# First layer's layer-norm statistics: combination, root and shift moved from the vector engine to GpSimd

A Trainium2 kernel in raw Bass, reviewed for correctness before it was run.

## The reference

~~~python
import numpy as np
import jax
import jax.numpy as jnp
def _softmax(x, axis=-1):
    return jax.nn.softmax(x, axis=axis)
def _gelu(x):
    return jax.nn.gelu(x, approximate=True)
def _silu(x):
    return jax.nn.silu(x)
def _sigmoid(x):
    return jax.nn.sigmoid(x)
def _layernorm(x, axis=-1, eps=1e-05):
    m = jnp.mean(x, axis=axis, keepdims=True)
    v = jnp.var(x, axis=axis, keepdims=True)
    return (x - m) / jnp.sqrt(v + eps)
def _scatter_add(tgt, idx, src, axis=0):
    return tgt.at[idx].add(src)
def _segment_sum(src, seg, n):
    return jax.ops.segment_sum(src, seg, n)
kernel_name = 'mk_adj_preln_d4_adj_r2_816b52'
def setup_inputs(seed: int=0):
    np.random.seed(seed)
    _w = jnp.asarray
    def _rec_inputs():
        import jax
        import jax.numpy as jnp
        _gk = jax.random.key(seed)
        x = -0.0003929 + 0.9999 * jax.random.normal(jax.random.fold_in(_gk, 1), (128, 64, 128), jnp.float32)
        _a = jax.random.bernoulli(jax.random.fold_in(_gk, 2), 0.0625, (64, 64))
        _a = jnp.logical_or(_a, jnp.swapaxes(_a, -1, -2))
        _a = jnp.logical_or(_a, jnp.eye(64, dtype=bool))
        _af = _a.astype(jnp.float32)
        _af = _af * jax.random.uniform(jax.random.fold_in(_gk, 3), (64, 64), jnp.float32, 0.05, 1)
        adj = _af
        return (x, adj)
    x, adj = _rec_inputs()
    def _L0_gnn_setup():
        import jax, jax.numpy as jnp
        import numpy as np
        EPS = 1e-05
        def _batchnorm(x, gamma, beta):
            mu = jnp.mean(x, axis=0)
            var = jnp.var(x, axis=0)
            return (x - mu) * jax.lax.rsqrt(var + EPS) * gamma + beta
        key = jax.random.key(seed)
        ks = jax.random.split(key, 4)
        b, n, d, h, o = (32, 1024, 128, 256, 128)
        features = jax.random.normal(ks[0], (b, n, d), dtype=jnp.float32)
        A = jax.random.uniform(ks[1], (n, n), dtype=jnp.float32)
        lim1 = float(np.sqrt(6.0 / (d + h)))
        W1 = jax.random.uniform(ks[2], (h, d), minval=-lim1, maxval=lim1, dtype=jnp.float32)
        b1 = jnp.zeros((h,), jnp.float32)
        lim2 = float(np.sqrt(6.0 / (h + o)))
        W2 = jax.random.uniform(ks[3], (o, h), minval=-lim2, maxval=lim2, dtype=jnp.float32)
        b2 = jnp.zeros((o,), jnp.float32)
        g1 = jnp.ones((h,), jnp.float32)
        be1 = jnp.zeros((h,), jnp.float32)
        g2 = jnp.ones((o,), jnp.float32)
        be2 = jnp.zeros((o,), jnp.float32)
        return {'features': features, 'A': A, 'W1': W1, 'b1': b1, 'g1': g1, 'be1': be1, 'W2': W2, 'b2': b2, 'g2': g2, 'be2': be2}
    _L0_gnn_all = _L0_gnn_setup()
    _L0_gnn_in = {k: v for k, v in _L0_gnn_all.items() if k in ('W1', 'b1', 'g1', 'be1', 'W2', 'b2', 'g2', 'be2')}
    del _L0_gnn_all
    def _L1_gnn_setup():
        import jax, jax.numpy as jnp
        import numpy as np
        B, T, D, H = (64, 1024, 128, 128)
        MAX_SKIP = 4
        def _lstm_last(Wih, Whh, bih, bhh, xs):
            N, _, Hd = xs.shape
            bias = bih + bhh
            def step(carry, x_t):
                h, c = carry
                g = x_t @ Wih.T + h @ Whh.T + bias
                i, f, gg, o = jnp.split(g, 4, axis=-1)
                c = jax.nn.sigmoid(f) * c + jax.nn.sigmoid(i) * jnp.tanh(gg)
                h = jax.nn.sigmoid(o) * jnp.tanh(c)
                return ((h, c), None)
            init = (jnp.zeros((N, Hd), xs.dtype), jnp.zeros((N, Hd), xs.dtype))
            (h_last, _), _ = jax.lax.scan(step, init, jnp.swapaxes(xs, 0, 1))
            return h_last
        key = jax.random.key(seed)
        ks = jax.random.split(key, 8)
        s = 0.05
        x = jax.random.normal(ks[0], (B, T, D), jnp.float32)
        adj = jax.random.uniform(ks[1], (T, T), jnp.float32) / T
        Wg0 = jax.random.normal(ks[2], (D, H), jnp.float32) * s
        bg0 = jnp.zeros((H,), jnp.float32)
        Wg1 = jax.random.normal(ks[3], (H, H), jnp.float32) * s
        bg1 = jnp.zeros((H,), jnp.float32)
        Wih = jax.random.normal(ks[4], (MAX_SKIP, 4 * H, H), jnp.float32) * s
        Whh = jax.random.normal(ks[5], (MAX_SKIP, 4 * H, H), jnp.float32) * s
        bih = jax.random.normal(ks[6], (MAX_SKIP, 4 * H), jnp.float32) * s
        bhh = jax.random.normal(ks[7], (MAX_SKIP, 4 * H), jnp.float32) * s
        return dict(x=x, adj=adj, Wg0=Wg0, bg0=bg0, Wg1=Wg1, bg1=bg1, Wih=Wih, Whh=Whh, bih=bih, bhh=bhh)
    _L1_gnn_all = _L1_gnn_setup()
    _L1_gnn_in = {k: v for k, v in _L1_gnn_all.items() if k in ('Wg0', 'bg0', 'Wg1', 'bg1', 'Wih', 'Whh', 'bih', 'bhh')}
    del _L1_gnn_all
    def _L2_gnn_setup():
        import jax, jax.numpy as jnp
        import numpy as np
        B, N, D_IN, HID, D_OUT = (64, 512, 128, 128, 128)
        key = jax.random.key(seed)
        kf, ka, kw1, kw2 = jax.random.split(key, 4)
        features = jax.random.normal(kf, (B, N, D_IN), dtype=jnp.float32)
        A = jax.random.uniform(ka, (N, N), dtype=jnp.float32)
        A = 0.5 * (A + A.T)
        lim1 = float(np.sqrt(6.0 / (D_IN + HID)))
        lim2 = float(np.sqrt(6.0 / (HID + D_OUT)))
        W1 = jax.random.uniform(kw1, (D_IN, HID), minval=-lim1, maxval=lim1, dtype=jnp.float32)
        b1 = jnp.zeros((HID,), jnp.float32)
        W2 = jax.random.uniform(kw2, (HID, D_OUT), minval=-lim2, maxval=lim2, dtype=jnp.float32)
        b2 = jnp.zeros((D_OUT,), jnp.float32)
        return {'features': features, 'A': A, 'W1': W1, 'b1': b1, 'W2': W2, 'b2': b2}
    _L2_gnn_all = _L2_gnn_setup()
    _L2_gnn_in = {k: v for k, v in _L2_gnn_all.items() if k in ('W1', 'b1', 'W2', 'b2')}
    del _L2_gnn_all
    def _L3_gnn_setup():
        import jax, jax.numpy as jnp
        import numpy as np
        N = 2048
        NFEAT, NHID, NCLASS = (128, 256, 128)
        B = 4
        def _slconv(x, adj, S, W):
            support = jnp.einsum('bnf,fh->bnh', x, W)
            weighting = adj * S
            return jnp.einsum('nm,bmh->bnh', weighting, support)
        key = jax.random.key(seed)
        ks = jax.random.split(key, 6)
        x = jax.random.normal(ks[0], (B, N, NFEAT), dtype=jnp.float32)
        adj = jax.random.uniform(ks[1], (N, N), dtype=jnp.float32)
        S = jnp.ones((N, N), dtype=jnp.float32)
        W1 = jax.random.normal(ks[2], (NFEAT, NHID), dtype=jnp.float32) / np.sqrt(NFEAT)
        W2 = jax.random.normal(ks[3], (NHID, 2 * NHID), dtype=jnp.float32) / np.sqrt(NHID)
        W3 = jax.random.normal(ks[4], (2 * NHID, NCLASS), dtype=jnp.float32) / np.sqrt(2 * NHID)
        return {'x': x, 'adj': adj, 'S': S, 'W1': W1, 'W2': W2, 'W3': W3}
    _L3_gnn_all = _L3_gnn_setup()
    _L3_gnn_in = {k: v for k, v in _L3_gnn_all.items() if k in ('W1', 'W2', 'W3')}
    del _L3_gnn_all
    return {'x': x, 'adj': adj, 'L0_gnn_W1': _L0_gnn_in['W1'], 'L0_gnn_b1': _L0_gnn_in['b1'], 'L0_gnn_g1': _L0_gnn_in['g1'], 'L0_gnn_be1': _L0_gnn_in['be1'], 'L0_gnn_W2': _L0_gnn_in['W2'], 'L0_gnn_b2': _L0_gnn_in['b2'], 'L0_gnn_g2': _L0_gnn_in['g2'], 'L0_gnn_be2': _L0_gnn_in['be2'], 'L1_gnn_Wg0': _L1_gnn_in['Wg0'], 'L1_gnn_bg0': _L1_gnn_in['bg0'], 'L1_gnn_Wg1': _L1_gnn_in['Wg1'], 'L1_gnn_bg1': _L1_gnn_in['bg1'], 'L1_gnn_Wih': _L1_gnn_in['Wih'], 'L1_gnn_Whh': _L1_gnn_in['Whh'], 'L1_gnn_bih': _L1_gnn_in['bih'], 'L1_gnn_bhh': _L1_gnn_in['bhh'], 'L2_gnn_W1': _L2_gnn_in['W1'], 'L2_gnn_b1': _L2_gnn_in['b1'], 'L2_gnn_W2': _L2_gnn_in['W2'], 'L2_gnn_b2': _L2_gnn_in['b2'], 'L3_gnn_W1': _L3_gnn_in['W1'], 'L3_gnn_W2': _L3_gnn_in['W2'], 'L3_gnn_W3': _L3_gnn_in['W3']}
def reference(x, adj, L0_gnn_W1, L0_gnn_b1, L0_gnn_g1, L0_gnn_be1, L0_gnn_W2, L0_gnn_b2, L0_gnn_g2, L0_gnn_be2, L1_gnn_Wg0, L1_gnn_bg0, L1_gnn_Wg1, L1_gnn_bg1, L1_gnn_Wih, L1_gnn_Whh, L1_gnn_bih, L1_gnn_bhh, L2_gnn_W1, L2_gnn_b1, L2_gnn_W2, L2_gnn_b2, L3_gnn_W1, L3_gnn_W2, L3_gnn_W3):
    import jax
    import jax.numpy as jnp
    def _L0_gnn_ref(features, A, W1, b1, g1, be1, W2, b2, g2, be2):
        import jax, jax.numpy as jnp
        import numpy as np
        EPS = 1e-05
        def _batchnorm(x, gamma, beta):
            mu = jnp.mean(x, axis=0)
            var = jnp.var(x, axis=0)
            return (x - mu) * jax.lax.rsqrt(var + EPS) * gamma + beta
        b, n, d = features.shape
        A_norm = A + jnp.eye(n, dtype=A.dtype)
        deg = jnp.sum(A_norm, axis=0) + jnp.sum(A_norm, axis=1) - jnp.diagonal(A_norm)
        dinv = jax.lax.rsqrt(deg)
        A_hat = A_norm * dinv[:, None] * dinv[None, :]
        agg = jnp.einsum('nm,bmd->bnd', A_hat, features)
        x = agg.reshape(-1, d)
        h = jax.nn.relu(_batchnorm(x @ W1.T + b1, g1, be1))
        out = h @ W2.T + b2
        out = _batchnorm(out, g2, be2)
        return out.reshape(b, n, -1)
    def _L1_gnn_ref(x, adj, Wg0, bg0, Wg1, bg1, Wih, Whh, bih, bhh):
        import jax, jax.numpy as jnp
        import numpy as np
        B, T, D, H = (64, 1024, 128, 128)
        MAX_SKIP = 4
        def _lstm_last(Wih, Whh, bih, bhh, xs):
            N, _, Hd = xs.shape
            bias = bih + bhh
            def step(carry, x_t):
                h, c = carry
                g = x_t @ Wih.T + h @ Whh.T + bias
                i, f, gg, o = jnp.split(g, 4, axis=-1)
                c = jax.nn.sigmoid(f) * c + jax.nn.sigmoid(i) * jnp.tanh(gg)
                h = jax.nn.sigmoid(o) * jnp.tanh(c)
                return ((h, c), None)
            init = (jnp.zeros((N, Hd), xs.dtype), jnp.zeros((N, Hd), xs.dtype))
            (h_last, _), _ = jax.lax.scan(step, init, jnp.swapaxes(xs, 0, 1))
            return h_last
        h = jax.nn.relu(jnp.einsum('ts,bsh->bth', adj, x @ Wg0 + bg0))
        h = jax.nn.relu(jnp.einsum('ts,bsh->bth', adj, h @ Wg1 + bg1))
        Bv, Tv, Hd = h.shape
        for p in range(1, MAX_SKIP + 1):
            nw = Tv // p
            wins = h[:, :nw * p, :].reshape(Bv * nw, p, Hd)
            last = _lstm_last(Wih[p - 1], Whh[p - 1], bih[p - 1], bhh[p - 1], wins)
            idx = jnp.arange(nw) * p + (p - 1)
            h = h.at[:, idx, :].set(last.reshape(Bv, nw, Hd))
        return h
    def _L2_gnn_ref(features, A, W1, b1, W2, b2):
        import jax, jax.numpy as jnp
        import numpy as np
        B, N, D_IN, HID, D_OUT = (64, 512, 128, 128, 128)
        deg = jnp.sum(A, axis=0) + jnp.sum(A, axis=1) - jnp.diagonal(A)
        d_inv_sqrt = jnp.where(deg > 0, jax.lax.rsqrt(deg), 0.0)
        L = jnp.diag(deg) - A
        L_norm = d_inv_sqrt[:, None] * L * d_inv_sqrt[None, :]
        _, U = jnp.linalg.eigh(L_norm)
        agg = jnp.einsum('mn,bnd->bmd', U.T, features)
        h = jax.nn.relu(agg @ W1 + b1)
        out = h @ W2 + b2
        return jnp.einsum('nm,bmd->bnd', U, out)
    def _L3_gnn_ref(x, adj, S, W1, W2, W3):
        import jax, jax.numpy as jnp
        import numpy as np
        N = 2048
        NFEAT, NHID, NCLASS = (128, 256, 128)
        B = 4
        def _slconv(x, adj, S, W):
            support = jnp.einsum('bnf,fh->bnh', x, W)
            weighting = adj * S
            return jnp.einsum('nm,bmh->bnh', weighting, support)
        h = jax.nn.relu(_slconv(x, adj, S, W1))
        h = jax.nn.relu(_slconv(h, adj, S, W2))
        return _slconv(h, adj, S, W3)
    h = jnp.maximum(_layernorm(x, axis=-1), 0.0)
    x = x + _L0_gnn_ref(h, adj, L0_gnn_W1, L0_gnn_b1, L0_gnn_g1, L0_gnn_be1, L0_gnn_W2, L0_gnn_b2, L0_gnn_g2, L0_gnn_be2)
    h = jnp.maximum(_layernorm(x, axis=-1), 0.0)
    x = x + _L1_gnn_ref(h, adj, L1_gnn_Wg0, L1_gnn_bg0, L1_gnn_Wg1, L1_gnn_bg1, L1_gnn_Wih, L1_gnn_Whh, L1_gnn_bih, L1_gnn_bhh)
    h = jnp.maximum(_layernorm(x, axis=-1), 0.0)
    x = x + _L2_gnn_ref(h, adj, L2_gnn_W1, L2_gnn_b1, L2_gnn_W2, L2_gnn_b2)
    h = jnp.maximum(_layernorm(x, axis=-1), 0.0)
    x = x + _L3_gnn_ref(h, adj, adj, L3_gnn_W1, L3_gnn_W2, L3_gnn_W3)
    return x
_drawn_inputs = setup_inputs
def setup_inputs(seed=0):
    import zlib
    import numpy as np
    out = dict(_drawn_inputs(seed))
    spreads = {'L0_gnn_b1': (0.0, 0.8),
     'L0_gnn_g1': (1.0, 0.2),
     'L0_gnn_be1': (0.0, 0.347),
     'L0_gnn_b2': (0.0, 0.8),
     'L0_gnn_g2': (1.0, 0.2),
     'L0_gnn_be2': (0.0, 0.1),
     'L1_gnn_bg0': (0.0, 0.542),
     'L1_gnn_bg1': (0.0, 0.729),
     'L2_gnn_b1': (0.0, 0.555),
     'L2_gnn_b2': (0.0, 0.4)}
    factors = {'L1_gnn_Whh': 8.0, 'L1_gnn_bih': 7.466, 'L1_gnn_bhh': 8.0}
    for name, (base, spread) in spreads.items():
        noise = np.random.default_rng([zlib.crc32(name.encode()), seed]).standard_normal(out[name].shape)
        drawn = base * np.exp(spread * noise) if base else spread * noise
        out[name] = jnp.asarray(drawn.astype(out[name].dtype))
    for name, factor in factors.items():
        out[name] = (out[name] * factor).astype(out[name].dtype)
    return out
~~~

## The kernel before

This version passed the check below.

Parts that the change does not touch are left out, as marked.

~~~python
import itertools
from contextlib import ExitStack
import numpy as np
import concourse.bass as bass
from concourse import mybir
F32 = mybir.dt.float32
ALU = mybir.AluOpType
ACT = mybir.ActivationFunctionType
AX = mybir.AxisListType.X
P = 128
GRAPHS, NODES, D = 128, 64, 128
TOKENS = GRAPHS * NODES
TILES = TOKENS // P
CH = 512
TPC = CH // P
NK = 4
SG = NK * CH
ITER = TOKENS // SG
NCHUNK = TOKENS // CH
EPS = 1e-5
MAX_SKIP = 4
SET = SG // 2
SGR = SET // NODES
TINY = 1e-30
HALF = NODES // 2
M = 32
ROUNDS = 2
REFLECTIONS = NODES - 2
# ... lines 29 to 47 left out
CONST_W = {k: v.shape[1] for k, v in constants().items()}
WEIGHT_W = {
# ... lines 50 to 54 left out
def offsets(widths):
    at, out = 0, {}
    for k, w in widths.items():
        out[k] = (at, at + w)
        at += w
    return out, at
class Steps:
    def __init__(self, before, names):
        self.before, self.names = before, names
    def at(self, i, name):
        return i * len(self.names) + (self.before + self.names.index(name) + 1)
    def start(self, i):
        return i * len(self.names) + self.before
    @property
    def end(self):
        return self.before + ITER * len(self.names)
BEGUN = 1
LN = ["stats", "aggr", "shift"]
LNP = ["var", "rstd"]
A_PE = Steps(BEGUN, ["agg", "w1"])
A_ACT = Steps(BEGUN, ["norm", "aggT", "y"])
A_DVE = Steps(BEGUN, LN)
B_PE = Steps(A_PE.end, ["w2"])
B_ACT = Steps(A_ACT.end, ["bn_relu", "y"])
B_DVE = Steps(A_DVE.end, ["bn_stats"])
class Order:
    def __init__(self, before, steps):
        self.before, self.steps = before, steps
    def at(self, i, name):
        return self.before + self.steps.index((i, name)) + 1
    @property
    def end(self):
        return self.before + len(self.steps)
GRAPH = ["agg", "g0", "g1", "agg2"]
C_PE = Order(B_PE.end, [(0, n) for n in ["turn"] + GRAPH]
             + [(j, n) for i in range(ITER) for j, names in ((i + 1, ["turn"]), (i - 1, ["turn_h"]), (i + 1, GRAPH))
                if 0 <= j < ITER for n in names])
C_ACT = Order(B_ACT.end, [(i, n) for i in range(ITER) for n in ["bn", "norm", "aggT", "relu0", "g1T"] + ["h"] * (i > 0)])
C_DVE = Order(B_DVE.end, [(0, n) for n in ["add"] + LN + ["bias"]]
              + [(j, n) for i in range(ITER) for j, names in ((i + 1, ["add"]), (i - 1, ["add_h"]), (i + 1, ["bias"]))
                 if 0 <= j < ITER for n in names])
def d_order(before, front, middle, rest, ahead=(), begun=(), first=True):
    steps = [(0, n) for n in ahead if first] + [(0, n) for n in begun]
    for i in range(ITER):
        steps += [(i, n) for n in front if (i, n) not in steps] + [(i - 1, n) for n in middle if i] + [(i, n) for n in rest]
        steps += [(i + 1, n) for n in ahead if i + 1 < ITER]
    return Order(before, steps + [(ITER - 1, n) for n in middle])
D_PE = d_order(C_PE.end, ["agg", "w1", "w2", "back"], ["s3", "mix3"], ["mix1", "s1", "mix2", "s2a", "s2b"],
               begun=["agg", "turn_h"])
D_ACT = d_order(C_ACT.end, ["aggT", "hid"], ["s3"], ["norm3", "mix1T", "relu1", "mix2T", "relu2a", "relu2b"],
                ["norm"])
D_DVE = d_order(C_DVE.end, ["half", "o", "add"] + [s + "3" for s in LN], ["add3"], ["half3"], LN, ["add_h"])
A_POOL = Steps(BEGUN, LNP)
C_POOL = Order(A_POOL.end, [(0, n) for n in LNP + ["h"]])
D_POOL = d_order(C_POOL.end, [s + "3" for s in LNP], [], [], LNP, first=False)
LSTM = [(1, 0, 0), (1, 0, 1)] + [(p, s, 0) for p in range(2, MAX_SKIP + 1) for s in range(p)]
GATE = {"i": 0, "f": 1, "g": 2, "o": 3}
TASKS = {
    (0, 1, 1): ("turn", 0), (1, 0, 0): ("turn", 1), (1, 0, 1): ("turn", 2), (1, 1, 0): ("turn", 3),
    (2, 0, 1): ("turn_h", 0), (2, 1, 1): ("turn_h", 1), (3, 0, 0): ("turn_h", 2), (3, 0, 1): ("turn_h", 3),
    (4, 1, 1): ("agg", 0), (5, 0, 0): ("agg", 1), (5, 0, 1): ("agg", 2), (5, 1, 0): ("agg", 3),
    (5, 1, 1): ("g0", 0), (6, 0, 0): ("g0", 1), (6, 0, 1): ("g0", 2), (6, 1, 0): ("g0", 3),
    (6, 1, 1): ("g1", 0), (7, 0, 1): ("g1", 1), (7, 1, 1): ("g1", 2), (8, 0, 0): ("g1", 3),
    (8, 0, 1): ("agg2", 0), (8, 1, 1): ("agg2", 1), (9, 0, 1): ("agg2", 2), (9, 1, 1): ("agg2", 3),
}
NORMED = {(4, 0): (0, 1), (4, 1): (2, 3)}
SCALED = {(0, 0): (0, 1), (0, 1): (2, 3)}
ON_VECTOR = 6
LAST_NORMED = {(9, 1): (0, 1), (10, 0): (2, 3)}
DONE_BY = {"turn": "add", "turn_h": "add_h", "agg": "aggT", "g0": "relu0", "g1": "g1T", "agg2": "bias"}
def tasks(i, r, q):
    for part in range(2):
        if (r, q, part) in TASKS:
            name, k = TASKS[r, q, part]
            j = i - 1 if name == "turn_h" else i + 1
            if 0 <= j < ITER:
                yield part, j, name, k
def gates(s):
    return "igo" if s == 0 else "igfo"
def lstm_steps():
    pe, act, pool = [], [], []
    for r, (p, s, _) in enumerate(LSTM):
        pe += [f"{g}{r}" for g in gates(s)]
        act += [f"{g}{r}" for g in gates(s)] + [f"tanh{r}"]
        pool += [f"ig{r}"] + ([f"fc{r}", f"c{r}"] if s else []) + [f"h{r}"]
    return Steps(BEGUN, pe), Steps(BEGUN, act), Steps(BEGUN, pool)
R_PE, R_ACT, R_POOL = lstm_steps()
LAST_GATES = [f"{g}{len(LSTM) - 1}" for g in gates(1)[1:]]
L0_FIRST = NCHUNK + 3
L0_SECOND = NCHUNK // 2 + 1
REFLECTED = L0_FIRST + L0_SECOND
PACE = 3.6
PACE_AV = 6.7
PACE_GRID = [47.0, 43.0]
PACE_TWIST = 40.0
PACE_SCAN = 14.0
PACE_LAST = 8.0
SMALL = 0.5
DVE_STEP = {"reflect": 0.24, "grid": 0.16, "twist": 0.27, "tail": 0.21}
SLOWED = 1.08
ROUND_TRIP = 0.8
BEGINS = 0.5
PASS = 2.1
LN_STEP = 0.5
LEAD_IN = {"bn": (0.0, 0.75), "turn": (1.0, 0.75), "add": (2.0, 2.0), "shift": (5.4, 2.0), "norm": (5.6, 2.0),
           "agg": (7.4, 2.2), "aggT": (8.6, 2.3), "g0": (9.4, 2.4), "relu0": (10.5, 2.5), "g1": (11.3, 2.6),
           "g1T": (12.5, 2.6), "agg2": (13.3, 2.6), "bias": (14.5, 2.6)}
def lead_in(*names):
    return sorted((LEAD_IN[n][0] + LEAD_IN[n][1] * k, n, k) for n in names for k in range(NK))
FIRST_AV = 11.5
def build(nc, x_in, cst_in, w_in, adj_in, out):
    ctx = ExitStack()
    with ctx:
        def sb(name, shape):
            return ctx.enter_context(nc.sbuf_tensor(name, shape, F32))
        def sem(name):
            return ctx.enter_context(nc.semaphore(name))
# ... lines 172 to 181 left out
        X = sb("X", [P, TILES * D])
        BIG = sb("BIG", [P, 2 * TOKENS])
        Y1 = BIG[:, :].rearrange("p (c t) -> p c t", c=2)
        Y2 = Y1[:, 0, :]
        PS = ctx.enter_context(nc.psum_tensor("PS", [P, 8, 512], F32))
# ... lines 187 to 190 left out
        AA = sb("AA", [P, NODES])
        BDA = sb("BDA", [P, P])
        BDAT = sb("BDAT", [P, P])
        BDHT = sb("BDHT", [P, P])
        BDST = sb("BDST", [P, P])
        BDU = sb("BDU", [P, P])
        BDUT = sb("BDUT", [P, P])
        BDP = sb("BDP", [P, P])
        BDR = sb("BDR", [P, P])
# ... lines 200 to 205 left out
        LS = sb("LS", [NODES, NODES])
        S = sb("S", [P, NODES + 1])
        NI = sb("NI", [P, NODES + 2])
        vcol = sb("vcol", [P, 1])
        wcol = sb("wcol", [P, 1])
        xrow = sb("xrow", [P, 2, NODES])
        urow = sb("urow", [P, NODES])
        junk = sb("junk", [P, NODES])
        junks = sb("junks", [P, 4, NODES])
        sc = sb("sc", [P, 40])
        Trow = sb("Trow", [P, 5, NODES])
        counts = sb("counts", [P, M + 1])
        Tdir = sb("Tdir", [P, 3, NODES])
        Z = sb("Z", [P, NODES + 1, M])
        xg = sb("xg", [P, M])
        Fq = sb("Fq", [P, 9, NODES])
        seg = sb("seg", [P, 4, 18])
        both_ways = sb("both_ways", [P, P])
        EV = sb("EV", [NODES, 12, P])
        lnv = sb("lnv", [P, 3, NK * TPC])
        stats = sb("stats", [P, NK, TPC, 6])
        mv = sb("mv", [P, NK, TPC, 2])
        rstd = sb("rstd", [P, NK, TPC])
        shift = sb("shift", [P, NK, TPC])
        T0 = sb("T0", [P, NK, CH])
        T1 = sb("T1", [P, NK, 2 * CH])
        ST1 = sb("ST1", [P, 2, NCHUNK, 6])
        ST2 = sb("ST2", [P, NCHUNK, 6])
        bnv = sb("bnv", [P, 16])
        LAT = BIG[:, TOKENS:2 * TOKENS]
        LB = LAT[:, 0:2 * 6 * 512].rearrange("p (s b n) -> p s b n", s=2, b=6)
        I_, G_, F_, O_, CELL, HP = range(6)
        H0 = LAT[:, 6144:6144 + SG]
        H1 = sb("H1", [P, SG])
        def H(i):
            return H1 if i % 2 else H0
        R1 = BIG[:, 0:4096].rearrange("p (k n) -> p k n", k=NK)
        A2 = BIG[:, 4096:8192].rearrange("p (k n) -> p k n", k=NK)
        R2 = BIG[:, 8192:16384].rearrange("p (k n) -> p k n", k=NK)
        ld_cst, ld_w, ld_adj, st_out = sem("ld_cst"), sem("ld_w"), sem("ld_adj"), sem("st_out")
# ... lines 246 to 254 left out
        pe_done, act_done, dve_done = sems("pe_done", NK), sems("act_done", NK), sems("dve_done", NK)
        pool_done = sems("pool_done", NK)
        degree, degree_root, norm2, norm_root, hh_norm2, hh_norm, hh_rec = (
            sem(n) for n in ("degree", "degree_root", "norm2", "norm_root", "hh_norm2", "hh_norm", "hh_rec"))
# ... lines 259 to 275 left out
        def by_tile_of_set(i, k):
            v = H(i)[:, (k // 2) * SET:(k // 2 + 1) * SET].rearrange("p (m b) -> p b m", b=SGR // 2)
            return v[:, (k % 2) * TPC:(k % 2 + 1) * TPC, :]
        def is_chunk(c):
            return 0 <= c < NCHUNK
        def l0_banks(c):
# ... lines 282 to 305 left out
        def _(sp):
            sp.dma_start(AA[0:NODES, :], adj_in).then_inc(ld_adj, 16)
            sp.dma_start(AA[NODES:P, :], adj_in).then_inc(ld_adj, 16)
            sp.dma_start(cst[:, :], cst_in).then_inc(ld_cst, 16)
            sp.dma_start(X[:, 0:SG], x_in[:, 0:SG]).then_inc(ld_x[0], 16)
            sp.dma_start(wts[:, :], w_in).then_inc(ld_w, 16)
            for i in range(1, ITER):
                sp.dma_start(X[:, i * SG:(i + 1) * SG], x_in[:, i * SG:(i + 1) * SG]).then_inc(ld_x[i], 16)
            for i in range(ITER):
                for k in range(NK):
# ... lines 316 to 320 left out
        def _(pe):
# ... lines 322 to 352 left out
            def eigen_products(lo):
# ... lines 354 to 378 left out
                VT, QT = EV[:, 2, 0:NODES], EV[:, 3, 0:NODES]
# ... lines 380 to 383 left out
                U = EV[:, 4, 0:NODES]
# ... lines 385 to 397 left out
            def agg(c):
                i, k = divmod(c, NK)
                pe.wait_ge(act_done[k], A_ACT.at(i, "norm"))
                if c >= 3:
                    pe.wait_ge(act_done[(c - 3) % NK], A_ACT.at((c - 3) // NK, "y"))
# ... lines 403 to 460 left out
            PRODUCT = CH * 4 / 2400
            def product(j, name, k, o):
# ... lines 463 to 472 left out
                elif name == "agg":
                    pe.wait_ge(act_done[k], C_ACT.at(j, "norm"))
                    tiles(o, k, T0[:, k, :], BDP[:, :])
                elif name == "g0":
# ... lines 477 to 486 left out
            def task(j, name, k):
                if held[0]:
                    before, what, c = held[0]
                    if what in ("agg", "g0", "g1"):
                        pe.wait_ge(act_done[c], C_ACT.at(before, DONE_BY[what]))
                    else:
                        pe.wait_ge(dve_done[c], C_DVE.at(before, DONE_BY[what]))
                product(j, name, k, task_bank)
                held[0] = (j, name, k)
            def lstm(i):
                rank = [[], []]
                for r, (p, s, part) in enumerate(LSTM):
                    there[i, r, "round"] = clock[0]
                    for q in range(2):
                        x, n = lstm_in(H(i), q, p, s, part)
                        todo = {half: (j, name, k) for half, j, name, k in tasks(i, r, q)}
                        if r == 0:
                            for k in (2 * q, 2 * q + 1):
                                if i:
                                    pe.wait_ge(act_done[k], C_ACT.at(i, "h"))
                                else:
                                    pe.wait_ge(pool_done[k], C_POOL.at(0, "h"))
                        elif p > 1 and s == 0:
                            pe.wait_ge(pool_set[q], R_POOL.at(i, f"h{r - 1}"))
                        def input_part(g):
# ... lines 512 to 517 left out
                            G = PS[:, 3 * q + m % 3, 0:n]
# ... lines 519 to 524 left out
                        for at, g in enumerate(gates(s)):
                            if s:
                                G, _ = ahead[at] if at < 3 else input_part(g)
# ... lines 528 to 549 left out
            def back_of_two(k, weights, columns, out_bank):
                for odd in range(2):
                    for g in range(2):
                        j = mm(out_bank(k + odd)[graph_rows(g ^ odd), :], weights[graph_rows(g), graph_rows(g)], T1[graph_rows(g), k + odd, columns])
                    j.then_inc(pe_done[k + odd], 1)
            def nodes_of_two(k, weights):
                for n, (t, odd) in enumerate(itertools.product(range(TPC), range(2))):
# ... lines 557 to 587 left out
            for i in range(ITER):
                for k in range(0, NK, 2):
                    for c in (k, k + 1):
                        pe.wait_ge(act_done[c], D_ACT.at(i, "norm"))
                        if i:
                            pe.wait_ge(act_done[c], D_ACT.at(i - 1, "relu2b"))
# ... lines 594 to 631 left out
                for k in range(NK):
                    pe.wait_ge(act_done[k], D_ACT.at(i, "relu1"))
                    nodes_of_hidden(k)
                for half, before in ((0, "mix2T"), (1, "relu2a")):
                    for k in range(NK):
                        pe.wait_ge(act_done[k], D_ACT.at(i, before))
                        for o in range(2):
                            for c in range(2):
                                j = mm(banks(k)[:, o, :],
                                       W("l3w2")[:, c * 512 + (2 * half + o) * P:c * 512 + (2 * half + o + 1) * P],
                                       A2[:, k, c * CH:(c + 1) * CH], start=(c == 0), stop=(c == 1))
                        j.then_inc(pe_done[k], 1)
            last_products(ITER - 1)
        @block.scalar
        def _(act):
            begin(act, act_done, act_set)
            def copy(k, dst, src, before, fn=ACT.Copy, **kw):
                act.wait_ge(pe_done[k], before)
                nc.scalar.activation(dst, src, fn, **kw).then_inc(act_done[k], 1)
            def norm_tiles(i, k, name, before, free):
                act.wait_ge(dve_done[k], before)
                act.wait_ge(pe_done[k], free)
                for t in range(TPC):
                    a = i * SG + k * CH + t * P
                    j = nc.scalar.activation(T0[:, k, t * P:(t + 1) * P], X[:, a:a + P], ACT.Relu,
                                             bias=shift[:, k, t:t + 1], scale=rstd[:, k, t:t + 1])
                j.then_inc(act_done[k], 1)
            act.wait_ge(ld_cst, 16)
            nc.scalar.activation(scratch[:, :], C("half"), ACT.Sigmoid)
            for n in range(L0_FIRST):
                if n == 2:
                    act.wait_ge(ld_w, 16)
                if is_chunk(n - 1):
                    i, k = divmod(n - 1, NK)
                    norm_tiles(i, k, "norm", A_DVE.at(i, "shift"), A_PE.start(i))
                if is_chunk(n - 2):
                    i, k = divmod(n - 2, NK)
                    act.wait_ge(pe_done[k], A_PE.at(i, "w1"))
                    for h in range(2):
                        j = nc.scalar.activation(Y1[:, h, (n - 2) * CH:(n - 1) * CH], l0_banks(n - 2)[:, h, :],
                                                 ACT.Identity, bias=W("b1")[:, h:h + 1])
                    j.then_inc(act_done[k], 1)
                if is_chunk(n - 1):
                    i, k = divmod(n - 1, NK)
                    copy(k, T1[:, k, 0:CH], l0_banks(n - 1)[:, 0, :], A_PE.at(i, "agg"))
            act.wait_ge(bn1_ready, 1)
            for c in range(NCHUNK + 2):
                if is_chunk(c):
                    i, k = divmod(c, NK)
                    act.wait_ge(pe_done[k], B_PE.start(i))
                    for h in range(2):
                        j = nc.scalar.activation(T1[:, k, h * CH:(h + 1) * CH], Y1[:, h, c * CH:(c + 1) * CH],
                                                 ACT.Relu, bias=bnv[:, 6 + h:7 + h], scale=bnv[:, 4 + h:5 + h])
                    j.then_inc(act_done[k], 1)
                if is_chunk(c - 2):
                    i, k = divmod(c - 2, NK)
                    copy(k, Y2[:, (c - 2) * CH:(c - 1) * CH], PS[:, (c - 2) % 6, :], B_PE.at(i, "w2"), ACT.Identity,
                         bias=W("b2"))
            act.wait_ge(bn2_ready, 1)
            def bn(i, k):
                act.wait_ge(pe_done[k], B_PE.end if i == 0 else C_PE.at(i - 1, "agg2"))
                nc.scalar.activation(T1[:, k, 0:CH], Y2[:, i * SG + k * CH:i * SG + (k + 1) * CH], ACT.Identity,
                                     bias=bnv[:, 13:14], scale=bnv[:, 12:13]).then_inc(act_done[k], 1)
            def norm(i, k):
                if i:
                    act.wait_ge(ln_ready, i)
                    act.wait_ge(pe_done[k], C_PE.at(i - 1, "g1"))
                else:
                    act.wait_ge(dve_done[k], C_DVE.at(0, "shift"))
                for t in range(TPC):
                    a = i * SG + k * CH + t * P
                    j = nc.scalar.activation(T0[:, k, t * P:(t + 1) * P], X[:, a:a + P], ACT.Relu,
                                             bias=shift[:, k, t:t + 1], scale=rstd[:, k, t:t + 1])
                j.then_inc(act_done[k], 1)
            def after(i, name, k, b):
# ... lines 707 to 710 left out
                elif name == "agg2":
                    act.wait_ge(dve_done[k], C_DVE.at(i, "bias"))
                    nc.scalar.activation(by_tile_of_set(i, k),
                                         T1[:, k, CH:2 * CH].rearrange("p (t m) -> p t m", t=TPC), ACT.Relu)\
                        .then_inc(act_done[k], 1)
            for at, name, k in lead_in("bn", "norm", "aggT", "relu0", "g1T"):
                if name == "bn":
                    bn(0, k)
                elif name == "norm":
                    norm(0, k)
                else:
                    after(0, {"aggT": "agg", "relu0": "g0", "g1T": "g1"}[name], k, l1_bank(k))
            for i in range(ITER):
                rank = [0, 0]
                late = []
                for r, (p, s, part) in enumerate(LSTM):
                    for q in range(2):
                        _, n = lstm_in(H(i), q, p, s, part)
                        act.wait_ge(pool_set[q], R_POOL.at(i, f"h{r - 1}") if r else R_POOL.start(i))
                        for at, g in enumerate(gates(s)):
                            act.wait_ge(pe_set[q], R_PE.at(i, f"{g}{r}"))
                            nc.scalar.activation(LB[:, q, {"i": I_, "g": G_, "f": F_, "o": O_}[g], 0:n],
                                                 PS[:, 3 * q + rank[q] % 3, 0:n],
# ... lines 734 to 745 left out
                        if i + 1 < ITER:
                            for k in SCALED.get((r, q), ()):
                                bn(i + 1, k)
                            for k in NORMED.get((r, q), ()):
                                norm(i + 1, k)
                        else:
                            for k in LAST_NORMED.get((r, q), ()):
                                norm_tiles(0, k, "norm", D_DVE.at(0, "shift"), C_PE.at(ITER - 1, "agg2"))
                        act.wait_ge(pool_set[q], R_POOL.at(i, f"c{r}" if s else f"ig{r}"))
                        nc.scalar.activation(LB[:, q, I_, 0:n], LB[:, q, CELL, 0:n], ACT.Tanh).then_inc(act_set[q], 1)
                assert not late
            def both(k):
                return banks(k).rearrange("p b n -> p (b n)")
            for i in range(ITER):
                for k in range(NK):
                    act.wait_ge(pe_done[k ^ 1], D_PE.at(i, "agg"))
                    copy(k, *graph_half(k, 0), D_PE.at(i, "agg"))
                for k in range(NK):
                    copy(k, T0[:, k, :], bank(k), D_PE.at(i, "w1"), ACT.Relu, bias=W("l2b1"))
                for k in range(NK):
                    if i:
                        copy(k, T1[:, k, CH:2 * CH], banks(k)[:, 1, :], D_PE.at(i - 1, "s3"))
                    norm_tiles(i, k, "norm3", D_DVE.at(i, "shift3"), D_PE.at(i, "w2"))
                for k in range(NK):
                    act.wait_ge(pe_done[k ^ 1], D_PE.at(i, "mix1"))
                    copy(k, *graph_half(k, 0), D_PE.at(i, "mix1"))
                for k in range(NK):
                    copy(k, R1[:, k, :], both(k), D_PE.at(i, "s1"), ACT.Relu)
                for k in range(NK):
                    copy(k, by_graph(A2[:, k, :]), banks(k).rearrange("p g (t n) -> p t g n", n=NODES), D_PE.at(i, "mix2"))
                for k in range(NK):
                    copy(k, R2[:, k, 0:1024], both(k), D_PE.at(i, "s2a"), ACT.Relu)
                for k in range(NK):
                    copy(k, R2[:, k, 1024:2048], both(k), D_PE.at(i, "s2b"), ACT.Relu)
                    if i + 1 < ITER:
                        norm_tiles(i + 1, k, "norm", D_DVE.at(i + 1, "shift"), D_PE.at(i, "mix1"))
            for k in range(NK):
                copy(k, T1[:, k, CH:2 * CH], banks(k)[:, 1, :], D_PE.at(ITER - 1, "s3"))
        @block.gpsimd
        def _(pool):
            begin(pool, pool_done, pool_set)
            mh = C("minus_half")
            def root(ap, out=None, e=None):
                o = ap if out is None else out
                return nc.gpsimd.tensor_tensor(o, ap, mh[:, 0:1] if e is None else e, ALU.pow)
            pool.wait_ge(ld_cst, 16)
            pool.wait_ge(degree, 1)
            nc.gpsimd.tensor_tensor(col[:, 4:6], col[:, 4:6], mh[:, 0:2], ALU.pow).then_inc(degree_root, 1)
            def layer_norm_roots(i, k, st, dst, sfx=""):
                pool.wait_ge(dve_done[k], dst.at(i, "aggr" + sfx))
                nc.gpsimd.tensor_scalar(rstd[:, k, :], mv[:, k, :, 1], EPS, None, ALU.add).then_inc(pool_done[k], 1)
                pool.wait_ge(pool_done[k], st.at(i, "var" + sfx))
                nc.gpsimd.tensor_tensor(rstd[:, k, :], rstd[:, k, :], mh[:, 0:TPC], ALU.pow).then_inc(pool_done[k], 1)
            def bn_roots(groups, at, seen, n):
                x, y = lnv[:, 0, 0:groups], lnv[:, 1, 0:groups]
                pool.wait_ge(bn_var, seen)
                nc.gpsimd.tensor_scalar(x, bnv[:, at + 1:at + 2 * groups:2], EPS, None, ALU.add).then_inc(bn_root, 1)
                pool.wait_ge(bn_root, n + 1)
                nc.gpsimd.tensor_tensor(y, x, mh[:, 0:groups], ALU.pow).then_inc(bn_root, 1)
            for r in range(REFLECTED):
                pool.wait_ge(hh_norm2, r + 1)
                root(sc[:, 36:37], sc[:, 3:4], C("half")).then_inc(hh_norm, 1)
                if is_chunk(r):
                    layer_norm_roots(r // NK, r % NK, A_POOL, A_DVE)
                if r == L0_FIRST - 1:
                    bn_roots(2, 0, 2, 0)
                if r == REFLECTED - 1:
                    bn_roots(1, 10, 3, 2)
            def product(q, name, out, a, b, op=ALU.mult):
                nc.gpsimd.tensor_tensor(out, a, b, op).then_inc(pool_set[q], 1)
            for k in range(NK):
                layer_norm_roots(0, k, C_POOL, C_DVE)
            for k in range(NK):
                pool.wait_ge(dve_done[k], C_DVE.at(0, "bias"))
                nc.gpsimd.tensor_scalar(by_tile_of_set(0, k), T1[:, k, CH:2 * CH].rearrange("p (t m) -> p t m", t=TPC),
                                        0.0, None, ALU.max).then_inc(pool_done[k], 1)
            for i in range(ITER):
                for r, (p, s, part) in enumerate(LSTM[:ON_VECTOR] if i == ITER - 1 else LSTM):
                    for q in range(2):
                        place, n = lstm_in(H(i), q, p, s, part)
                        ig, gg, ff, oo, cell, hp = (LB[:, q, b, 0:n] for b in (I_, G_, F_, O_, CELL, HP))
                        pool.wait_ge(act_set[q], R_ACT.at(i, f"g{r}"))
                        product(q, "ig", gg if s else cell, ig, gg)
                        if s:
                            pool.wait_ge(act_set[q], R_ACT.at(i, f"f{r}"))
                            product(q, "fc", cell, cell, ff)
                            pool.wait_ge(pool_set[q], R_POOL.at(i, f"fc{r}"))
                            product(q, "c", cell, cell, gg, ALU.add)
                        pool.wait_ge(act_set[q], R_ACT.at(i, f"tanh{r}"))
                        if s < p - 1:
                            product(q, "h", hp, ig, oo)
# ... lines 837 to 841 left out
            for i in range(ITER + 1):
                for k in range(NK):
                    if i:
                        layer_norm_roots(i - 1, k, D_POOL, D_DVE, "3")
                for k in range(NK):
                    if 0 < i < ITER:
                        layer_norm_roots(i, k, D_POOL, D_DVE)
        @block.vector
        def _(dve):
# ... lines 851 to 855 left out
            def before_next():
                return l1_next[0] is not None and (taken[0] >= len(sent) or l1_next[0] <= sent[taken[0]])
            def busy(us):
                dclock[0] += us
# ... lines 860 to 940 left out
            ROOT_MAGIC = float(0x5F3359DF)
            ROOT_C, ROOT_MID = 2.89, 1.8895053
            ROOT_A, ROOT_B = -10.0 / 3.0 * ROOT_MID ** 2, 5.0 * ROOT_MID ** 4
            ROOT_SCALE = -3.0 / (8.0 * ROOT_MID ** 5)
# ... lines 945 to 1336 left out
            def norm_roots(do, wait, later):
# ... lines 1338 to 1357 left out
                wait()
                do(v.tensor_scalar(rstd[:, :, :].rearrange("p k t -> p (k t)"), y, ROOT_SCALE, None, ALU.mult))
                yield later()
                wait()
            def layer_norms(i, at):
# ... lines 1363 to 1366 left out
                for k in range(NK):
                    dve.wait_ge(dve_done[k], C_DVE.at(i, "add"))
                    for t in range(TPC):
                        a = i * SG + k * CH + t * P
                        yield later()
                        do(v.bn_stats(stats[:, k, t, :], X[:, a:a + P]))
                yield later()
                wait()
                for k in range(NK):
                    for t in range(TPC):
                        yield later()
                        do(v.bn_aggr(mv[:, k, t, :], stats[:, k, t, :]))
                yield later()
                wait()
                dve.wait_ge(act_done[NK - 1], C_ACT.at(i - 1, "norm"))
                mean, _ = moments()
                yield from norm_roots(do, wait, later)
                v.scalar_tensor_tensor(shift[:, :, :].rearrange("p k t -> p (k t)"), mean, -1.0,
                                       rstd[:, :, :].rearrange("p k t -> p (k t)"), ALU.mult, ALU.mult)\
                    .then_inc(ln_ready, 1)
            def stats_of(i, k, st, sfx=""):
                for t in range(TPC):
                    a = i * SG + k * CH + t * P
                    j = v.bn_stats(stats[:, k, t, :], X[:, a:a + P])
                    if t < TPC - 1:
                        yield
                j.then_inc(dve_done[k], 1)
                yield
                dve.wait_ge(dve_done[k], st.at(i, "stats" + sfx))
                for t in range(TPC):
                    j = v.bn_aggr(mv[:, k, t, :], stats[:, k, t, :])
                    if t < TPC - 1:
                        yield
                j.then_inc(dve_done[k], 1)
                yield
            def shift_of(i, k, pst, sfx=""):
                dve.wait_ge(pool_done[k], pst.at(i, "rstd" + sfx))
                v.scalar_tensor_tensor(shift[:, k, :], mv[:, k, :, 0], -1.0, rstd[:, k, :], ALU.mult, ALU.mult)\
                    .then_inc(dve_done[k], 1)
            def l0_first(n):
                if is_chunk(n - 1):
                    shift_of((n - 1) // NK, (n - 1) % NK, A_POOL)
                    yield
                def hidden_stats(h):
                    c = n - 3
                    dve.wait_ge(act_done[c % NK], A_ACT.at(c // NK, "y"))
                    v.bn_stats(ST1[:, h, c, :], Y1[:, h, c * CH:(c + 1) * CH]).then_inc(hidden_seen, 1)
                if is_chunk(n - 3):
                    hidden_stats(0)
                    yield
                if is_chunk(n):
                    i, k = divmod(n, NK)
                    if k == 0:
                        dve.wait_ge(ld_x[i], 16)
                    if i:
                        dve.wait_ge(act_done[k], A_ACT.at(i - 1, "norm"))
                    yield from stats_of(i, k, A_DVE)
                if is_chunk(n - 3):
                    hidden_stats(1)
                    yield
            def l0_second(m):
                for c in (2 * m - 2, 2 * m - 1):
                    if is_chunk(c):
                        i, k = divmod(c, NK)
                        dve.wait_ge(act_done[k], B_ACT.at(i, "y"))
                        v.bn_stats(ST2[:, c, :], Y2[:, c * CH:(c + 1) * CH]).then_inc(dve_done[k], 1)
                        yield
                        if c % 2 == 0:
                            yield
                            yield
            def b1(n, m=1):
                return bnv[:, n:n + m]
            nb = [0]
            def bn_scales(st, groups, g, be, at, ready, roots):
                for c in range(groups):
# ... lines 1442 to 1455 left out
                dve.wait_ge(bn_ops, nb[0])
                v.tensor_tensor(shft, be, shft, ALU.subtract).then_inc(ready, 1)
                yield
            def hidden_scales():
                dve.wait_ge(hidden_seen, 2 * NCHUNK)
                yield from bn_scales(lambda c: ST1[:, c, :, :].rearrange("p n s -> p (n s)"), 2, W("g1"), W("be1"), 0,
                                     bn1_ready, 2)
            def out_scales():
                for k in range(NK):
                    dve.wait_ge(dve_done[k], B_DVE.end)
                yield from bn_scales(lambda c: ST2[:, :, :].rearrange("p n s -> p (n s)"), 1, W("g2"), W("be2"), 10,
                                     bn2_ready, 4)
            for r in range(REFLECTED):
# ... lines 1469 to 1486 left out
            def by_tile(ap):
                return ap.rearrange("p (t n) -> p t n", t=TPC)
            def add_to_state(k, i, before):
                dve.wait_ge(pe_done[k], before)
                v.tensor_tensor(X[:, chunk_cols(i, k)], X[:, chunk_cols(i, k)], bank(k), ALU.add)\
                    .then_inc(dve_done[k], 1)
# ... lines 1493 to 1501 left out
            def l1_instructions():
# ... lines 1503 to 1516 left out
                def last_stats():
# ... lines 1518 to 1522 left out
                    for k in range(NK):
                        dve.wait_ge(act_done[k], C_ACT.at(ITER - 1, "norm"))
                        for _ in stats_of(0, k, D_DVE, ""):
                            yield later()
                    for k in range(NK):
                        dve.wait_ge(dve_done[k], D_DVE.at(0, "aggr"))
                    yield from norm_roots(do, wait, later)
                    for k in range(NK):
                        v.scalar_tensor_tensor(shift[:, k, :], mv[:, k, :, 0], -1.0, rstd[:, k, :], ALU.mult, ALU.mult)\
# ... lines 1532 to 1549 left out
                for i in range(ITER):
# ... lines 1551 to 1556 left out
                    else:
                        yield from behind
                        yield from last_stats()
            def add(i, k, src, before):
                dve.wait_ge(pe_done[k], before)
                x = X[:, i * SG + k * CH:i * SG + (k + 1) * CH]
                v.tensor_tensor(x, x, src, ALU.add).then_inc(dve_done[k], 1)
# ... lines 1564 to 1631 left out
PREP = {"BDA": 1, "BDAT": 2, "hat_rows": 11, "lap_rows": 18, "S": 24, "biases": 30, "diagonals": 32, "bound": 45,
        "ways": 63, "V": 104, "VT": 106, "U": 108, "AU": 111, "ritz": 116, "I+E": 129, "all": 135}
def kernel(x, adj, **w):
# ... lines 1635 to 1663 left out
    args = [nc.dram_tensor(n, a.shape, F32, kind="ExternalInput").ap() for n, a in arrays.items()]
    args.append(nc.dram_tensor("out", (P, TILES * D), F32, kind="ExternalOutput").ap())
# ... lines 1666 to 1670 left out
~~~

## The change

In the first pass of layer 0 the vector engine is shared with the Householder reflections, so the change leaves it only the four `bn_stats` of each chunk. GpSimd then combines the even and odd halves itself, forms the variance plus `EPS`, takes the power −0.5 and writes `rstd` and `shift`. ScalarE's normalisation waits on GpSimd's semaphore instead of the vector engine's. Empty yields (`AFTER_STATS`) keep `hidden_stats(1)` near its old slot among the reflection's instructions.

~~~diff
--- before.py
+++ after.py
@@ -70,11 +70,12 @@
         return self.before + ITER * len(self.names)
 BEGUN = 1
 LN = ["stats", "aggr", "shift"]
 LNP = ["var", "rstd"]
+WHOLE_LN = ["apart", "both", "sum", "square", "mean_sum", "minus_mean", "between", "var", "rstd", "shift"]
 A_PE = Steps(BEGUN, ["agg", "w1"])
 A_ACT = Steps(BEGUN, ["norm", "aggT", "y"])
-A_DVE = Steps(BEGUN, LN)
+A_DVE = Steps(BEGUN, ["stats"])
 B_PE = Steps(A_PE.end, ["w2"])
 B_ACT = Steps(A_ACT.end, ["bn_relu", "y"])
 B_DVE = Steps(A_DVE.end, ["bn_stats"])
 class Order:
@@ -103,9 +104,9 @@
                begun=["agg", "turn_h"])
 D_ACT = d_order(C_ACT.end, ["aggT", "hid"], ["s3"], ["norm3", "mix1T", "relu1", "mix2T", "relu2a", "relu2b"],
                 ["norm"])
 D_DVE = d_order(C_DVE.end, ["half", "o", "add"] + [s + "3" for s in LN], ["add3"], ["half3"], LN, ["add_h"])
-A_POOL = Steps(BEGUN, LNP)
+A_POOL = Steps(BEGUN, WHOLE_LN)
 C_POOL = Order(A_POOL.end, [(0, n) for n in LNP + ["h"]])
 D_POOL = d_order(C_POOL.end, [s + "3" for s in LNP], [], [], LNP, first=False)
 LSTM = [(1, 0, 0), (1, 0, 1)] + [(p, s, 0) for p in range(2, MAX_SKIP + 1) for s in range(p)]
 GATE = {"i": 0, "f": 1, "g": 2, "o": 3}
@@ -140,8 +141,9 @@
     return Steps(BEGUN, pe), Steps(BEGUN, act), Steps(BEGUN, pool)
 R_PE, R_ACT, R_POOL = lstm_steps()
 LAST_GATES = [f"{g}{len(LSTM) - 1}" for g in gates(1)[1:]]
 L0_FIRST = NCHUNK + 3
+AFTER_STATS = 5
 L0_SECOND = NCHUNK // 2 + 1
 REFLECTED = L0_FIRST + L0_SECOND
 PACE = 3.6
 PACE_AV = 6.7
@@ -223,8 +225,9 @@
         both_ways = sb("both_ways", [P, P])
         EV = sb("EV", [NODES, 12, P])
         lnv = sb("lnv", [P, 3, NK * TPC])
         stats = sb("stats", [P, NK, TPC, 6])
+        lnp = sb("lnp", [P, 5, TPC])
         mv = sb("mv", [P, NK, TPC, 2])
         rstd = sb("rstd", [P, NK, TPC])
         shift = sb("shift", [P, NK, TPC])
         T0 = sb("T0", [P, NK, CH])
@@ -647,10 +650,10 @@
             begin(act, act_done, act_set)
             def copy(k, dst, src, before, fn=ACT.Copy, **kw):
                 act.wait_ge(pe_done[k], before)
                 nc.scalar.activation(dst, src, fn, **kw).then_inc(act_done[k], 1)
-            def norm_tiles(i, k, name, before, free):
-                act.wait_ge(dve_done[k], before)
+            def norm_tiles(i, k, name, before, free, by=None):
+                act.wait_ge((by or dve_done)[k], before)
                 act.wait_ge(pe_done[k], free)
                 for t in range(TPC):
                     a = i * SG + k * CH + t * P
                     j = nc.scalar.activation(T0[:, k, t * P:(t + 1) * P], X[:, a:a + P], ACT.Relu,
@@ -662,9 +665,9 @@
                 if n == 2:
                     act.wait_ge(ld_w, 16)
                 if is_chunk(n - 1):
                     i, k = divmod(n - 1, NK)
-                    norm_tiles(i, k, "norm", A_DVE.at(i, "shift"), A_PE.start(i))
+                    norm_tiles(i, k, "norm", A_POOL.at(i, "shift"), A_PE.start(i), by=pool_done)
                 if is_chunk(n - 2):
                     i, k = divmod(n - 2, NK)
                     act.wait_ge(pe_done[k], A_PE.at(i, "w1"))
                     for h in range(2):
@@ -795,8 +798,31 @@
                 pool.wait_ge(dve_done[k], dst.at(i, "aggr" + sfx))
                 nc.gpsimd.tensor_scalar(rstd[:, k, :], mv[:, k, :, 1], EPS, None, ALU.add).then_inc(pool_done[k], 1)
                 pool.wait_ge(pool_done[k], st.at(i, "var" + sfx))
                 nc.gpsimd.tensor_tensor(rstd[:, k, :], rstd[:, k, :], mh[:, 0:TPC], ALU.pow).then_inc(pool_done[k], 1)
+            def whole_layer_norm(i, k):
+                def see(name):
+                    pool.wait_ge(pool_done[k], A_POOL.at(i, name))
+                g = nc.gpsimd
+                even, odd, m2_even, m2_odd = (stats[:, k, :, n] for n in (1, 4, 2, 5))
+                apart, mean2, m2, between, var = (lnp[:, n, :] for n in range(5))
+                pool.wait_ge(dve_done[k], A_DVE.at(i, "stats"))
+                g.tensor_tensor(apart, even, odd, ALU.subtract).then_inc(pool_done[k], 1)
+                g.tensor_tensor(mean2, even, odd, ALU.add).then_inc(pool_done[k], 1)
+                g.tensor_tensor(m2, m2_even, m2_odd, ALU.add).then_inc(pool_done[k], 1)
+                see("apart")
+                g.tensor_tensor(between, apart, apart, ALU.mult).then_inc(pool_done[k], 1)
+                see("sum")
+                g.tensor_scalar(m2, m2, 1.0 / P, EPS, ALU.mult, ALU.add).then_inc(pool_done[k], 1)
+                g.tensor_scalar(mean2, mean2, -0.5, None, ALU.mult).then_inc(pool_done[k], 1)
+                see("square")
+                g.tensor_scalar(between, between, 0.25, None, ALU.mult).then_inc(pool_done[k], 1)
+                see("between")
+                g.tensor_tensor(var, m2, between, ALU.add).then_inc(pool_done[k], 1)
+                see("var")
+                g.tensor_tensor(rstd[:, k, :], var, mh[:, 0:TPC], ALU.pow).then_inc(pool_done[k], 1)
+                see("rstd")
+                g.tensor_tensor(shift[:, k, :], mean2, rstd[:, k, :], ALU.mult).then_inc(pool_done[k], 1)
             def bn_roots(groups, at, seen, n):
                 x, y = lnv[:, 0, 0:groups], lnv[:, 1, 0:groups]
                 pool.wait_ge(bn_var, seen)
                 nc.gpsimd.tensor_scalar(x, bnv[:, at + 1:at + 2 * groups:2], EPS, None, ALU.add).then_inc(bn_root, 1)
@@ -805,9 +831,9 @@
             for r in range(REFLECTED):
                 pool.wait_ge(hh_norm2, r + 1)
                 root(sc[:, 36:37], sc[:, 3:4], C("half")).then_inc(hh_norm, 1)
                 if is_chunk(r):
-                    layer_norm_roots(r // NK, r % NK, A_POOL, A_DVE)
+                    whole_layer_norm(r // NK, r % NK)
                 if r == L0_FIRST - 1:
                     bn_roots(2, 0, 2, 0)
                 if r == REFLECTED - 1:
                     bn_roots(1, 10, 3, 2)
@@ -1403,11 +1429,8 @@
                 dve.wait_ge(pool_done[k], pst.at(i, "rstd" + sfx))
                 v.scalar_tensor_tensor(shift[:, k, :], mv[:, k, :, 0], -1.0, rstd[:, k, :], ALU.mult, ALU.mult)\
                     .then_inc(dve_done[k], 1)
             def l0_first(n):
-                if is_chunk(n - 1):
-                    shift_of((n - 1) // NK, (n - 1) % NK, A_POOL)
-                    yield
                 def hidden_stats(h):
                     c = n - 3
                     dve.wait_ge(act_done[c % NK], A_ACT.at(c // NK, "y"))
                     v.bn_stats(ST1[:, h, c, :], Y1[:, h, c * CH:(c + 1) * CH]).then_inc(hidden_seen, 1)
@@ -1419,9 +1442,16 @@
                     if k == 0:
                         dve.wait_ge(ld_x[i], 16)
                     if i:
                         dve.wait_ge(act_done[k], A_ACT.at(i - 1, "norm"))
-                    yield from stats_of(i, k, A_DVE)
+                    for t in range(TPC):
+                        a = i * SG + k * CH + t * P
+                        j = v.bn_stats(stats[:, k, t, :], X[:, a:a + P])
+                        if t == TPC - 1:
+                            j.then_inc(dve_done[k], 1)
+                        yield
+                for _ in range(AFTER_STATS):
+                    yield
                 if is_chunk(n - 3):
                     hidden_stats(1)
                     yield
             def l0_second(m):
~~~

## The check

The check is the build for the chip, then a run in the instruction-level simulator with its race detector on. The run must end, and the outputs must be finite and agree with the reference within bounds. The ways it can end:

A. it passes
B. a data race: two accesses to the same memory (SBUF, PSUM or DRAM) that nothing orders, a PSUM bank conflict among them
C. a semaphore race: a wait that different increments can meet, or an increment or clear that is not ordered with a wait and can change what the wait sees
D. deadlock or hang: instructions wait on each other for ever, whether the build finds the cycle, the simulator stops, or the run times out
E. NaN or inf turns up in an output or on the way
F. wrong values: finite, but they differ from the reference by more than the check allows
G. a read of memory that was never written or still holds another tile's data, or an access out of bounds
H. the build refuses the kernel: no space, an operand or instruction that the hardware rules do not allow, or a check of the builder such as low-precision accumulation
I. the chip stops the program with an error

## The review, before the run

**Counts.** `WHOLE_LN` has ten names and `whole_layer_norm` issues ten increments of `pool_done[k]`. They come in the same order: apart, both, sum, square, mean_sum, minus_mean, between, var, rstd, shift. With `ITER` = 4, `A_POOL.end` is 1 + 40 = 41, and `C_POOL` and `D_POOL` follow from it. `A_DVE` has one name, and the vector engine increments `dve_done[k]` once per chunk, at `t == TPC - 1`. `B_DVE` and later orders derive from it. Each of these semaphores has one engine as its source and that engine completes in order, so `see("apart")` with two later increments in flight is sound.

**Read after write on GpSimd.**
- `square` follows `see("apart")`.
- Both in-place scalings follow `see("sum")` (base+3), which covers `both` (base+2).
- The 0.25 scaling follows `see("square")`.
- `var` follows `see("between")` (base+7), which covers `mean_sum` (base+5).
- The power follows `see("var")`.
- `shift` follows `see("rstd")` (base+9), which covers `minus_mean` (base+6).

**Across engines.**
- `stats[:, k]`: the vector engine rewrites it only after `act_done[k]` reaches `A_ACT.at(i - 1, "norm")`. That norm waited for GpSimd's `shift` of the same chunk, so GpSimd's reads are over.
- `rstd[:, k]` and `shift[:, k]`: GpSimd rewrites them after `stats` of the new chunk, which already waited for ScalarE's norm of the old one.
- X for ScalarE: `ld_x` to vector engine to GpSimd to ScalarE is a complete chain.
- Entry to layer 1: the vector engine has waited on layer 0's `y`. ScalarE issues `y` after all the norms, so `stats` and `shift` are free.

**Scratch reuse.** `lnp` is one buffer for all chunks and deserves the least trust. The last readers of slots 0, 2, 3 and 4 are all awaited inside the call. Slot 1 (`mean2`) is read last by `shift`, which GpSimd does not await. The next chunk's `g.tensor_tensor(mean2, even, odd, ALU.add)` overwrites it.

The scheduled chain through ScalarE reaches only the `shift` two chunks back: `hidden_stats(0)` waits for `y` of n−3, issued after norm n−2. The remaining order is GpSimd's program order, with `root` and `apart` in between. Possibly it is also the vector engine's wait on `hh_norm`, if that precedes the last `bn_stats`; the lines that would show this are left out.

Physically this is a write after a read on one in-order engine, and each core handles the same partitions in both instructions. The GPSIMD Engine Reference in the Trainium skill warns of a core reading partitions that another core wrote, which is not this case. A detector that honours only semaphores could still report it.

**Deadlock.** Before, GpSimd at step r waited for `aggr` of chunk r; now it waits for the earlier `stats` of chunk r, and `whole_layer_norm` waits for nothing else outside GpSimd. `shift` becomes available earlier in program order. Apart from the load wait on `ld_x[i]`, the vector engine's waits in `l0_first(n)` concern chunks n−3 and n−4, whose producers stand in earlier steps. A steady step keeps 11 yields: 1+1+4+4+1 before, 1+4+5+1 now. The tail steps gain idle yields, harmless if the filler is drained at each reflection, as the varying old lengths imply.

**Numerics.** `bn_stats` yields count, mean and sum of squared deviations for even and odd elements, so indices 1, 4, 2, 5 fit. Each half has 64 of 128 elements, so variance = (m2e+m2o)/128 + (me−mo)²/4 and mean = (me+mo)/2. `shift` = −0.5·(me+mo)·rstd matches. `EPS` is added once. All values are written before use, so no NaN source appears.

**Build.** `lnp` takes 80 bytes per partition. The operands are plain strided SBUF views, and no PSUM operand reaches GpSimd. No visible user of `A_DVE.at(…, "shift")` or `"aggr"` remains.

Chances: A 0.66, B 0.21, C 0.02, D 0.03, E 0.01, F 0.04, G 0.01, H 0.02, I 0.00.

Forecast: A.

## The result

The version failed with a data race.

~~~text
RaceCondition: Single-core race (core 0)
WRITE(lnp) without proper synchronization with prior op READ(lnp) which is Pool instruction #17, but this WRITE is only synchronized with Pool instructions through #16.
Prior Instruction I-5791 :  PL TensorTensor wait:S[pool_done0]>=10 out=[dt.float32@shift_set:[[16, 128], [1, 4]]] in=[dt.float32@lnp_set+4:[[20, 128], [1, 4]], dt.float32@rstd_set:[[16, 128], [1, 4]]] op=AluOpType.mult  update:S[pool_done0]++1
Current Instruction I-5796 :  PL TensorTensor out=[dt.float32@lnp_set+4:[[20, 128], [1, 4]]] in=[dt.float32@stats_set+25:[[96, 128], [6, 4]], dt.float32@stats_set+28:[[96, 128], [6, 4]]] op=AluOpType.add  update:S[pool_done1]++1
~~~

## The repair

A later version passed the same check. Against the failing version:

~~~diff
--- before.py
+++ after.py
@@ -220,19 +220,19 @@
         Tdir = sb("Tdir", [P, 3, NODES])
         Z = sb("Z", [P, NODES + 1, M])
         xg = sb("xg", [P, M])
         Fq = sb("Fq", [P, 9, NODES])
         seg = sb("seg", [P, 4, 18])
         both_ways = sb("both_ways", [P, P])
         EV = sb("EV", [NODES, 12, P])
         lnv = sb("lnv", [P, 3, NK * TPC])
         stats = sb("stats", [P, NK, TPC, 6])
-        lnp = sb("lnp", [P, 5, TPC])
+        lnp = sb("lnp", [P, NK, 5, TPC])
         mv = sb("mv", [P, NK, TPC, 2])
         rstd = sb("rstd", [P, NK, TPC])
         shift = sb("shift", [P, NK, TPC])
         T0 = sb("T0", [P, NK, CH])
         T1 = sb("T1", [P, NK, 2 * CH])
         ST1 = sb("ST1", [P, 2, NCHUNK, 6])
         ST2 = sb("ST2", [P, NCHUNK, 6])
         bnv = sb("bnv", [P, 16])
         LAT = BIG[:, TOKENS:2 * TOKENS]
@@ -798,19 +798,19 @@
                 pool.wait_ge(dve_done[k], dst.at(i, "aggr" + sfx))
                 nc.gpsimd.tensor_scalar(rstd[:, k, :], mv[:, k, :, 1], EPS, None, ALU.add).then_inc(pool_done[k], 1)
                 pool.wait_ge(pool_done[k], st.at(i, "var" + sfx))
                 nc.gpsimd.tensor_tensor(rstd[:, k, :], rstd[:, k, :], mh[:, 0:TPC], ALU.pow).then_inc(pool_done[k], 1)
             def whole_layer_norm(i, k):
                 def see(name):
                     pool.wait_ge(pool_done[k], A_POOL.at(i, name))
                 g = nc.gpsimd
                 even, odd, m2_even, m2_odd = (stats[:, k, :, n] for n in (1, 4, 2, 5))
-                apart, mean2, m2, between, var = (lnp[:, n, :] for n in range(5))
+                apart, mean2, m2, between, var = (lnp[:, k, n, :] for n in range(5))
                 pool.wait_ge(dve_done[k], A_DVE.at(i, "stats"))
                 g.tensor_tensor(apart, even, odd, ALU.subtract).then_inc(pool_done[k], 1)
                 g.tensor_tensor(mean2, even, odd, ALU.add).then_inc(pool_done[k], 1)
                 g.tensor_tensor(m2, m2_even, m2_odd, ALU.add).then_inc(pool_done[k], 1)
                 see("apart")
                 g.tensor_tensor(between, apart, apart, ALU.mult).then_inc(pool_done[k], 1)
                 see("sum")
                 g.tensor_scalar(m2, m2, 1.0 / P, EPS, ALU.mult, ALU.add).then_inc(pool_done[k], 1)
                 g.tensor_scalar(mean2, mean2, -0.5, None, ALU.mult).then_inc(pool_done[k], 1)
~~~

## Which parts matter

Each of these was run through the same check:

- only the part of the repair at lines 229 to 229 (from `lnp = sb("lnp", [P, 5, TPC])`) of the failing version: was refused by the build ("IndexError: index 4 for dimension 1 is out of range [0, 4) for [128, 4, 5, 4]. Note bass does not support negative indexing. /   line 787, in build: @block.gpsimd /   line 835, in _: whole_layer_norm(r // NK, r % NK)")
- only the part of the repair at lines 807 to 807 (from `apart, mean2, m2, between, var = (lnp[:, n, :] for n in range(5))`) of the failing version: was refused by the build ("IndexError: too many indices for AP: access pattern is 3-dimensional, but 4 were indexed /   line 787, in build: @block.gpsimd /   line 835, in _: whole_layer_norm(r // NK, r % NK)")

## Why

**The fault.** `lnp = sb("lnp", [P, 5, TPC])` is one scratch buffer that all chunks share. Each call of `whole_layer_norm` ends with `g.tensor_tensor(shift[:, k, :], mean2, rstd[:, k, :], ALU.mult)`, which reads slot 1 of `lnp` (`mean2`). Nothing in the call waits for that read. The next call writes the same slot with `g.tensor_tensor(mean2, even, odd, ALU.add)`.

**Reading the message.**
- The prior instruction waits for `pool_done0` >= 10, reads `lnp_set+4` and writes `shift_set`. `A_POOL.at(0, "rstd")` is BEGUN 1 plus position 9, which is 10. This is the `shift` of chunk i=0, k=0.
- Offset 4 is slot 1, because a slot holds `TPC` = 4 elements.
- The current instruction reads `stats_set+25` and `+28`. One k of `stats` holds 4·6 = 24 elements, so these are entries 1 and 4 of k=1. It adds them into `lnp_set+4`, so it is the `mean2` sum of chunk 1.
- The write is "only synchronized with Pool instructions through #16", and the read is #17. In code order the power that writes `rstd` stands directly before `shift`, and GpSimd awaits it with `see("rstd")`. That fits #16, if the numbers follow issue order.

**Why no semaphore closes the gap.**
- For chunk 1 the wait `dve.wait_ge(act_done[k], A_ACT.at(i - 1, "norm"))` does not exist, since `if i:` is false.
- The wait on `A_DVE.at(i, "stats")` therefore brings no knowledge of chunk 0's `shift` by this route.
- The message also shows that no other chain, the reflection's semaphores included, reached #17 by then.
- In later chunks the visible chain through ScalarE's `y` reaches the `shift` two chunks back, so the previous chunk's stays uncovered by it. Only the first pair was reported.

**The repair.** `lnp` becomes `[P, NK, 5, TPC]`, and the call takes `lnp[:, k, n, :]`. Adjacent chunks now use different bytes. The same bytes return four chunks later, and that reuse is ordered by semaphores:
1. GpSimd's `shift` of (i−1, k) raises `pool_done[k]`.
2. ScalarE's `norm_tiles` waits for it (`by=pool_done`) and raises `act_done[k]`.
3. The vector engine waits for `A_ACT.at(i - 1, "norm")` before the new `bn_stats`, then raises `dve_done[k]`.
4. GpSimd waits for `A_DVE.at(i, "stats")` before it touches `lnp[:, k]`.

So the repair cures the missing order and does not merely hide it.

**The parts.** The two lines are one edit. The declaration alone is refused because `lnp[:, n, :]` with n = 4 overruns the new dimension of size 4. The indexing alone is refused because four indices meet a three-dimensional buffer. These runs show only that neither line builds without the other; they say nothing of the race separately.

The step counts, `AFTER_STATS`, the arithmetic and ScalarE's changed wait are untouched by the repair, and the later version passed with them.

A `see("shift")` at the end of the call would also order the pair, at the price of a wait per chunk (not run).

## On a chip

Harm on a chip is unlikely, though nothing shown settles it. The skill's GPSIMD Engine Reference says a core starts the next instruction once it has finished its own share, and it reports stale data where a different core wrote the partitions; here each core reads and then overwrites its own partitions, with `root` and `apart` issued in between. No chip run is shown, and that page measures no write after read of this kind.

## The review in hindsight

The review found the exact pair: slot 1, read last by `shift`, "which GpSimd does not await", and overwritten by the next chunk's `mean2` sum. It gave B 0.21 and still forecast A.

What went wrong is the weight put on "Physically this is a write after a read on one in-order engine". That bears on whether the chip would suffer, but the check is a race detector in a simulator. The review leaned towards a detector that accepts GpSimd's program order for a write after a read, and gave the opposite possibility, which it named, too little weight.

The code gave reason to weigh it higher. The neighbours `stats`, `mv`, `rstd` and `shift` all carry an `NK` dimension, and `lnp` does not. In the kernel before the change, the vector engine's reuse of `mv[:, k]` after its own `shift_of` read was covered by semaphores: ScalarE's norm waited for that shift, and the vector engine waited for the norm before the new statistics. The changed code itself waits for every result it reads on the same engine. An unawaited reuse on one engine was therefore new among the layer-norm lines shown.

The rest held up: the counts, the chain reaching two chunks back, and the awaited readers of slots 0, 2, 3 and 4.

## What to carry to other kernels

When work moves to another engine with a new scratch buffer, list the last reader of every slot on each engine and find the semaphore wait or explicit drain that orders it before the slot's next write in the following trip. The race detector run here did not accept program order on GpSimd for this write after a read. For a buffer used in a rotating pipeline, check for the rotation's dimension with a complete semaphore chain back to the same slot, or for a wait, direct or through other engines, on its last reader, or an explicit drain behind it.
